# A change to a kernel

A Trainium2 kernel in raw Bass. Each change is traced through the code before it is run; then its result is given, and at the end why.

## The inputs

The reference program's inputs, by name, type and shape:

~~~text
L0_attn_x: float32 [4, 2048, 512]
L0_attn_mu_r: float32 [512]
L0_attn_mu_k: float32 [512]
L0_attn_mu_v: float32 [512]
L0_attn_wkv_w: float32 [512]
L0_attn_wkv_u: float32 [512]
L0_attn_Wr: float32 [512, 512]
L0_attn_Wk: float32 [512, 512]
L0_attn_Wv: float32 [512, 512]
L0_attn_Wo: float32 [512, 512]
L0_ffn_W1: float32 [2048, 512]
L0_ffn_W2: float32 [512, 2048]
L0_ffn_W3: float32 [2048, 512]
~~~

## The kernel

This version passes the check below.

~~~python
from contextlib import ExitStack
import concourse.bass as bass
import numpy as np
from concourse import mybir
B, T, C, H = 4, 2048, 512, 2048
P = 128
N = 512
CHUNKS = B * T // N
CHUNKS_PER_ROW = T // N
KT = C // P
TT = N // P
FT = H // P
EPS = 1e-5
START = -1e38
LAG = 2
RING = 4
W2_LOADS = 4
RAW = 4
MIX_AHEAD = 3
HID_SLOTS = 3
STATS_AT = 1
CENTRE_AT = 9
def unit_order():
    order = [(q, kt) for q in ("k", "v", "r") for kt in range(KT)]
    for j in range(FT):
        order += [("w1", j), ("w3", j)]
        if j >= LAG:
            order.append(("w2", j - LAG))
        c, behind = divmod(j - 5, 4)
        if behind == 0 and c >= 0:
            order.append(("wo", c))
    return order + [("w2", FT - 2), ("wo", KT - 1), ("w2", FT - 1)]
UNITS = unit_order()
UNIT_AT = {u: n for n, u in enumerate(UNITS)}
NU = len(UNITS)
RESIDENT = [u for u in UNITS if u[0] != "w2"][1::4]
RESIDENT_AT = {u: n for n, u in enumerate(RESIDENT)}
EARLY = RESIDENT[:4]
STREAMED = [u for u in UNITS if u not in RESIDENT_AT]
STREAMED_AT = {u: n for n, u in enumerate(STREAMED)}
TURNS = len(STREAMED) // RING
assert len(STREAMED) % RING == 0
SPLIT_AHEAD = 4
LO_BY_DVE = 14
BY_DVE, BY_POOL = UNITS[:LO_BY_DVE], UNITS[LO_BY_DVE:]
RAW_ORDER = [u for u in UNITS if u[0] != "w2"]
def in_slot(units, slot):
    return [u for u in units if u not in EARLY and UNIT_AT[u] % RING == slot]
def split_in_step(j):
    units = units_of_step(j + 1) if j else []
    soon = [u for u in units if UNIT_AT[u] - RING <= UNIT_AT[("w1", j)]]
    return soon, units[len(soon):]
def units_of_step(j):
    return [u for u in UNITS[12:] if (
        j == (u[1] if u[0] in ("w1", "w3") else min(u[1] + LAG, FT) if u[0] == "w2"
              else min(4 * u[1] + 5, FT)))]
def build(nc, x, x_t, w_units, vectors, hadamard, out):
    f32, f32r = mybir.dt.float32, mybir.dt.float32r
    ALU, ACT = mybir.AluOpType, mybir.ActivationFunctionType
    split = nc.dram_tensor("split_units", [NU, P, 2 * C], f32, kind="Internal").ap()
    token_rows = nc.dram_tensor("token_rows", [2, N], f32, kind="Internal").ap()
    half_turned = nc.dram_tensor("half_turned", [FT * P, C], f32, kind="Internal").ap()
    ctx = ExitStack()
    with ctx:
        def sb(name, shape, dt=f32, stack=ctx):
            return stack.enter_context(nc.sbuf_tensor(name, shape, dt))
        def sem(name):
            return ctx.enter_context(nc.semaphore(name))
        had = sb("had", [P, 2, P])
        vec = sb("vec", [P, 5, KT])
        one_less_mu = sb("one_less_mu", [P, 3, KT])
        decay = sb("decay", [P, KT])
        exp_w = sb("exp_w", [P, KT])
        keep = sb("keep", [P, CHUNKS + 1])
        keep3 = sb("keep3", [P, 3 * (CHUNKS + 1)])
        reset3 = sb("reset3", [P, 3 * (CHUNKS + 1)])
        half = sb("half", [P, TT])
        carry = sb("carry", [P, KT, 3])
        carry_kept = sb("carry_kept", [P, 3])
        stats = sb("stats", [P, TT, 6])
        mean_var = sb("mean_var", [P, TT, 2])
        var_eps = sb("var_eps", [P, TT])
        mean_rstd = sb("mean_rstd", [P, 2, TT])
        banks = [ctx.enter_context(nc.psum_tensor(f"bank{i}", [P, N], f32)) for i in range(4)]
        acc = [ctx.enter_context(nc.psum_tensor(f"acc{i}", [P, C], f32)) for i in range(TT)]
        xrow = sb("xrow", [P, TT, C])
        xt = sb("xt", [P, KT, N + 1])
        xs = sb("xs", [P, 2, KT, N], f32r)
        mixf = [sb(f"mixf{i}", [P, N]) for i in range(MIX_AHEAD)]
        mix = [sb(f"mix{i}", [P, 2, N], f32r) for i in range(MIX_AHEAD)]
        tok = mix[MIX_AHEAD - 1][:, :, :].bitcast(f32)
        kvr = sb("kvr", [P, 3, KT, N])
        hidf = [sb(f"hidf{i}", [P, N]) for i in range(HID_SLOTS - 1)]
        hid = [sb(f"hid{i}", [P, 2, N], f32r) for i in range(HID_SLOTS)]
        raw = [sb(f"raw{i}", [P, C]) for i in range(RAW)]
        ring = [sb(f"ring{i}", [P, 2, C], f32r) for i in range(RING)]
        res = sb("res", [P, TT, C])
        resident = [sb(f"resident{i}", [P, 2, C], f32r) for i in range(len(EARLY))]
        with ExitStack() as early:
            fly = [sb(f"fly{i}", [P, FT, C], f32, early) for i in range(2)]
        att = [sb(f"att{i}", [P, 2, N], f32r) for i in range(2)]
        tmp = [sb(f"tmp{i}", [P, N]) for i in range(7)]
        pab = sb("pab", [P, 3, N + 1])
        hidf.append(sb(f"hidf{HID_SLOTS - 1}", [P, N]))
        resident += [sb(f"resident{i}", [P, 2, C], f32r) for i in range(len(EARLY), len(RESIDENT))]
        per = {}
        def counted(name, n):
            s = sem(name)
            per[s.name] = n
            return s
        vec_loaded = sem("vec_loaded")
        had_loaded = sem("had_loaded")
        const_made = sem("const_made")
        decay_made = sem("decay_made")
        x0_loaded = [sem(f"x0_loaded{i}") for i in range(TT)]
        w2_loaded = [sem(f"w2_loaded{i}") for i in range(W2_LOADS)]
        raw_loaded = [sem(f"raw_loaded{i}") for i in range(RAW)]
        late_loaded = sem("late_loaded")
        unit_stored = [sem(f"unit_stored{i}") for i in range(RING)]
        x_loaded = counted("x_loaded", 16)
        xt_loaded = counted("xt_loaded", 16)
        tok_stored = counted("tok_stored", 16)
        tok_loaded = counted("tok_loaded", 16)
        res_loaded = counted("res_loaded", 16)
        out_stored = counted("out_stored", 16)
        slot_loaded = [counted(f"slot_loaded{i}", 16 * TURNS) for i in range(RING)]
        w2_psum = sem("w2_psum")
        w2_copied = sem("w2_copied")
        turned_stored = sem("turned_stored")
        turned_loaded = [sem(f"turned_loaded{i}") for i in range(W2_LOADS)]
        unit_hi = sem("unit_hi")
        lo_dve, lo_pool = sem("lo_dve"), sem("lo_pool")
        unit_done = counted("unit_done", NU)
        rkv_bank = counted("rkv_bank", 9)
        acc_tile = counted("acc_tile", TT - 1)
        kvr_ready = counted("kvr_ready", 12)
        mix_prev = counted("mix_prev", 12)
        mix_hi = counted("mix_hi", 12)
        xs_hi = counted("xs_hi", KT)
        wkv_exp = counted("wkv_exp", 16)
        gate_tanh = counted("gate_tanh", FT)
        hid_hi = counted("hid_hi", FT)
        att_hi = counted("att_hi", KT)
        mix_full = counted("mix_full", 12)
        mix_lo = counted("mix_lo", 12)
        xs_lo = counted("xs_lo", KT)
        exp_arg = counted("exp_arg", 16)
        hid_full = counted("hid_full", FT)
        hid_lo = counted("hid_lo", FT)
        att_full = counted("att_full", KT)
        att_lo = counted("att_lo", KT)
        out_ready = counted("out_ready", TT)
        var_ready = counted("var_ready", 1)
        xt_ready = counted("xt_ready", 2)
        shift_ready = counted("shift_ready", 1)
        vec_step = sem("vec_step")
        rstd_ready = counted("rstd_ready", 1)
        def wait(eng, s, t, k):
            value = t * per[s.name] + k
            if not isinstance(value, int) or value > 0:
                eng.wait_ge(s, value)
        def wait_unit(eng, t, unit):
            wait(eng, unit_done, t, UNIT_AT[unit] + 1)
        def wait_item(eng, t, n):
            wait(eng, unit_done, t, n + 1 if n >= 0 else n + 13 - NU)
        block = ctx.enter_context(nc.Block())
        def over_chunks(eng, chunk):
            chunk(0)
            with eng.Fori(1, CHUNKS - 1) as t:
                chunk(t)
            chunk(CHUNKS - 1)
        def is_last(t):
            return isinstance(t, int) and t == CHUNKS - 1
        def place(unit):
            return resident[RESIDENT_AT[unit]] if unit in EARLY else ring[UNIT_AT[unit] % RING]
        def source(unit):
            return fly[1][:, unit[1], :] if unit[0] == "w2" else raw[RAW_ORDER.index(unit) % RAW][:, :]
        def wait_split(eng, unit):
            if unit in BY_POOL:
                eng.wait_ge(lo_pool, BY_POOL.index(unit) + 1)
            else:
                eng.wait_ge(lo_dve, BY_DVE.index(unit) + 1)
        @block.sync
        def _(sp):
            def rows(a, t):
                return a[bass.ds(t * N, N), :].rearrange("(t p) c -> p t c", p=P)
            def load_x(t):
                wait(sp, var_ready, t - 1, 1)
                sp.dma_start(xrow[:, :, :], x[bass.ds(t * N, N), :].rearrange("(p t) c -> p t c", t=TT))\
                    .then_inc(x_loaded, 16)
            def load_x_t(t):
                wait(sp, shift_ready, t, 1)
                sp.dma_start(xt[:, :, 1:N + 1], x_t[bass.ds(t * N, N), :].rearrange("(p k) n -> p k n", k=KT))\
                    .then_inc(xt_loaded, 16)
            def store_token_rows(t):
                wait(sp, rstd_ready, t, 1)
                sp.dma_start(token_rows.rearrange("a (p t) -> p a t", t=TT), mean_rstd[:, :, :])\
                    .then_inc(tok_stored, 16)
            def load_token_rows(t):
                wait(sp, tok_stored, t, 16)
                sp.dma_start(tok[:, :, :], token_rows.partition_broadcast(P)).then_inc(tok_loaded, 16)
            def load_residual(t):
                wait(sp, out_stored, t - 1, 16)
                sp.dma_start(res[:, :, :], rows(x, t)).then_inc(res_loaded, 16)
            def store(t):
                wait(sp, out_ready, t, TT)
                sp.dma_start(rows(out, t), res[:, :, :]).then_inc(out_stored, 16)
            def load_raw(m):
                if m >= RAW:
                    wait_split(sp, RAW_ORDER[m - RAW])
                name, i = RAW_ORDER[m]
                sp.dma_start(raw[m % RAW][:, :], w_units[name][i]).then_inc(raw_loaded[m % RAW], 16)
            def wait_stored(unit):
                slot = UNIT_AT[unit] % RING
                sp.wait_ge(unit_stored[slot], 16 * len(in_slot(UNITS[:UNIT_AT[unit] + 1], slot)))
            def store_half_turned():
                for i in range(W2_LOADS):
                    tiles = FT // W2_LOADS
                    sp.wait_ge(w2_copied, tiles * (i + 1))
                    sp.dma_start(half_turned[i * tiles * P:(i + 1) * tiles * P, :].rearrange("(j p) c -> p j c", p=P),
                                 fly[1][:, i * tiles:(i + 1) * tiles, :]).then_inc(turned_stored, 16)
            def load_half_turned():
                sp.wait_ge(w2_psum, FT)
                sp.wait_ge(turned_stored, 16 * W2_LOADS)
                by_row = half_turned.rearrange("(q l) c -> q l c", l=FT)
                for i in range(W2_LOADS):
                    tiles = slice(i * FT // W2_LOADS, (i + 1) * FT // W2_LOADS)
                    sp.dma_start(fly[0][:, tiles, :], by_row[:, tiles, :]).then_inc(turned_loaded[i], 16)
            def first_chunk():
                for n, unit in enumerate(UNITS):
                    wait_split(sp, unit)
                    if unit not in EARLY:
                        sp.dma_start(split[n].rearrange("p (a c) -> p a c", a=2),
                                     ring[n % RING][:, :, :].bitcast(f32)).then_inc(unit_stored[n % RING], 16)
                    if unit in RAW_ORDER and RAW_ORDER.index(unit) + RAW < len(RAW_ORDER):
                        load_raw(RAW_ORDER.index(unit) + RAW)
                    if unit == ("w1", 1):
                        load_x(1)
                    if unit == ("w1", 3):
                        load_x_t(1)
                    if unit == ("w1", 8):
                        store_token_rows(1)
                    if unit == ("w1", 9):
                        load_token_rows(1)
                    if unit == ("w1", 6):
                        load_residual(0)
            def chunk(t):
                second = isinstance(t, int) and t == 1
                for n, unit in enumerate(STREAMED):
                    if second and n < RING:
                        sp.wait_ge(unit_stored[n], 16 * len(in_slot(UNITS, n)))
                    if second:
                        wait_stored(unit)
                    if second and n < RING:
                        wait(sp, unit_done, 0, UNIT_AT[in_slot(UNITS, n)[-1]] + 1)
                    else:
                        wait(sp, unit_done, t, UNIT_AT[STREAMED[n - RING]] + 1 - (NU if n < RING else 0))
                    sp.dma_start(ring[n % RING][:, :, :].bitcast(f32),
                                 split[UNIT_AT[unit]].rearrange("p (a c) -> p a c", a=2))\
                        .then_inc(slot_loaded[n % RING], 16)
                    if second and n < len(RESIDENT) - len(EARLY):
                        late = RESIDENT[len(EARLY) + n]
                        wait_stored(late)
                        sp.dma_start(resident[len(EARLY) + n][:, :, :].bitcast(f32),
                                     split[UNIT_AT[late]].rearrange("p (a c) -> p a c", a=2))\
                            .then_inc(late_loaded, 16)
                    if n == 4 and not is_last(t):
                        load_x(t + 1)
                    if n == 13 and not is_last(t):
                        load_x_t(t + 1)
                    if n == 30 and not is_last(t):
                        store_token_rows(t + 1)
                    if n == 33 and not is_last(t):
                        load_token_rows(t + 1)
                    if n == 9:
                        store(t - 1)
                    if n == 20:
                        load_residual(t)
            for tt in range(TT):
                sp.dma_start(xrow[:, tt, :], x[0:N, :].rearrange("(p t) c -> p t c", t=TT)[:, tt, :])\
                    .then_inc(x0_loaded[tt], 16)
            sp.dma_start(vec[:, :, :], vectors).then_inc(vec_loaded, 16)
            sp.dma_start(xt[:, :, 1:N + 1], x_t[0:N, :].rearrange("(p k) n -> p k n", k=KT)).then_inc(xt_loaded, 16)
            sp.dma_start(had[:, :, :], hadamard).then_inc(had_loaded, 16)
            for i in range(W2_LOADS):
                tiles = slice(i * FT // W2_LOADS, (i + 1) * FT // W2_LOADS)
                sp.dma_start(fly[0][:, tiles, :],
                             w_units["w2"][tiles].rearrange("j p c -> p j c")).then_inc(w2_loaded[i], 16)
            for m in range(RAW):
                load_raw(m)
            store_half_turned()
            load_half_turned()
            first_chunk()
            chunk(1)
            with sp.Fori(2, CHUNKS - 1) as t:
                chunk(t)
            chunk(CHUNKS - 1)
            for tt in range(TT):
                wait(sp, out_ready, CHUNKS - 1, tt + 1)
                row = (CHUNKS - 1) * N + tt * P
                sp.dma_start(out[row:row + P, :], res[:, tt, :]).then_inc(out_stored, 16)
            wait(sp, out_stored, CHUNKS - 1, 16 * TT)
        @block.gpsimd
        def _(pool):
            def inverse_root(t):
                wait(pool, var_ready, t, 1)
                wait(pool, tok_stored, t - 1, 16)
                pool.tensor_tensor(mean_rstd[:, 1, :], var_eps[:, :], half[:, :], ALU.pow).then_inc(rstd_ready, 1)
            pool.wait_ge(const_made, 1)
            inverse_root(0)
            for i, unit in enumerate(BY_POOL):
                pool.wait_ge(unit_hi, UNIT_AT[unit] + 1)
                pool.tensor_tensor(place(unit)[:, 1, :], source(unit), place(unit)[:, 0, :].bitcast(f32),
                                   ALU.subtract).then_inc(lo_pool, 1)
                if unit == split_in_step(TT + 2)[0][-1]:
                    inverse_root(1)
            with pool.Fori(2, CHUNKS) as t:
                inverse_root(t)
        @block.tensor
        def _(pe):
            def weights(t, unit):
                if isinstance(t, int) and t == 0:
                    wait_split(pe, unit)
                    return place(unit)
                if unit in RESIDENT_AT:
                    if isinstance(t, int) and t == 1 and unit not in EARLY:
                        pe.wait_ge(late_loaded, 16 * (len(RESIDENT) - len(EARLY)))
                    return resident[RESIDENT_AT[unit]]
                n = STREAMED_AT[unit]
                wait(pe, slot_loaded[n % RING], t - 1, 16 * (n // RING + 1))
                return ring[n % RING]
            def rkv_item(t, n):
                q, kt = divmod(n, KT)
                w = weights(t, UNITS[n])
                m_in = mix[n % MIX_AHEAD]
                wait(pe, mix_hi, t, n + 1)
                wait(pe, mix_lo, t, n + 1)
                for m in range(KT):
                    if kt == 0:
                        if q == 0 and m % 2 == 0:
                            wait(pe, hid_full, t - 1, FT - 1 + m // 2)
                        elif q:
                            wait(pe, kvr_ready, t, KT * (q - 1) + m + 1)
                    col = slice(m * P, (m + 1) * P)
                    pe.matmul(banks[m][:, :], w[:, 0, col], m_in[:, 0, :], start=kt == 0, stop=False)
                    pe.matmul(banks[m][:, :], w[:, 1, col], m_in[:, 0, :], start=False, stop=False)
                    last = pe.matmul(banks[m][:, :], w[:, 0, col], m_in[:, 1, :], start=False,
                                     stop=kt == KT - 1)
                    if m == KT - 1:
                        last.then_inc(unit_done, 1)
                    elif kt == KT - 1:
                        last.then_inc(rkv_bank, 1)
            def up(t, j):
                b = 2 * (j % 2)
                if j == 0:
                    wait(pe, kvr_ready, t, 10)
                    wait(pe, xs_hi, t, KT)
                    wait(pe, xs_lo, t, KT)
                elif j == 1:
                    wait(pe, kvr_ready, t, 12)
                else:
                    wait(pe, hid_full, t, j - 1)
                for n, name in enumerate(("w1", "w3")):
                    w = weights(t, (name, j))
                    for kt in range(KT):
                        col = slice(kt * P, (kt + 1) * P)
                        pe.matmul(banks[b + n][:, :], w[:, 0, col], xs[:, 0, kt, :], start=kt == 0, stop=False)
                        pe.matmul(banks[b + n][:, :], w[:, 1, col], xs[:, 0, kt, :], start=False, stop=False)
                        last = pe.matmul(banks[b + n][:, :], w[:, 0, col], xs[:, 1, kt, :], start=False,
                                         stop=kt == KT - 1)
                    last.then_inc(unit_done, 1)
            def down(t, unit, a, first=False, final=False):
                w = weights(t, unit)
                for tt in range(TT):
                    col = slice(tt * P, (tt + 1) * P)
                    if first and isinstance(t, int) and t == 0:
                        pe.wait_ge(w2_copied, 2 * FT - TT + tt + 1)
                    elif first:
                        wait(pe, out_ready, t - 1, tt + 1)
                    pe.matmul(acc[tt][:, :], a[:, 0, col], w[:, 0, :], start=first, stop=False)
                    pe.matmul(acc[tt][:, :], a[:, 1, col], w[:, 0, :], start=False, stop=False)
                    last = pe.matmul(acc[tt][:, :], a[:, 0, col], w[:, 1, :], start=False, stop=final)
                    if tt == TT - 1:
                        last.then_inc(unit_done, 1)
                    elif final:
                        last.then_inc(acc_tile, 1)
            def ffn_down(t, j):
                wait(pe, hid_hi, t, j + 1)
                wait(pe, hid_lo, t, j + 1)
                down(t, ("w2", j), hid[j % HID_SLOTS], first=j == 0, final=j == FT - 1)
            def att_down(t, c):
                wait(pe, att_hi, t, c + 1)
                wait(pe, att_lo, t, c + 1)
                down(t, ("wo", c), att[c % 2])
            def turn_across_tiles():
                for j in range(FT):
                    pe.wait_ge(turned_loaded[j * W2_LOADS // FT], 16)
                    pe.wait_ge(w2_copied, FT + j + 1 - TT)
                    pe.matmul(acc[j % TT][:, :], had[:, 1, :], fly[0][:, j, :], start=True, stop=True)\
                        .then_inc(w2_psum, 1)
            def chunk(t):
                for n in range(12):
                    rkv_item(t, n)
                if isinstance(t, int) and t == 0:
                    turn_across_tiles()
                for j in range(FT):
                    up(t, j)
                    if j >= LAG:
                        ffn_down(t, j - LAG)
                    if j >= 5 and j % 4 == 1:
                        att_down(t, (j - 5) // 4)
                ffn_down(t, FT - 2)
                att_down(t, KT - 1)
                ffn_down(t, FT - 1)
            pe.wait_ge(had_loaded, 16)
            for j in range(FT):
                pe.wait_ge(w2_loaded[j * W2_LOADS // FT], 16)
                if j >= TT:
                    pe.wait_ge(w2_copied, j + 1 - TT)
                pe.matmul(acc[j % TT][:, :], had[:, 0, :], fly[0][:, j, :], start=True, stop=True).then_inc(w2_psum, 1)
            over_chunks(pe, chunk)
        @block.scalar
        def _(act):
            def mix_first(t, n):
                q, kt = divmod(n, KT)
                if n == 0:
                    wait(act, shift_ready, t, 1)
                if q == 0 and kt % 2 == 0:
                    wait(act, xt_ready, t, kt // 2 + 1)
                wait(act, mix_lo, t, n + 1 - MIX_AHEAD)
                act.activation(mixf[n % MIX_AHEAD][:, :], xt[:, kt, 0:N], ACT.Copy,
                               scale=one_less_mu[:, q, kt:kt + 1]).then_inc(mix_prev, 1)
            def mix_second(t, n):
                wait(act, mix_full, t, n + 1)
                wait_item(act, t, n - MIX_AHEAD)
                act.activation(mix[n % MIX_AHEAD][:, 0, :], mixf[n % MIX_AHEAD][:, :],
                               ACT.Copy).then_inc(mix_hi, 1)
            def evacuate(t, q):
                for m in range(KT):
                    if m < KT - 1:
                        wait(act, rkv_bank, t, 3 * q + m + 1)
                    else:
                        wait_item(act, t, 4 * q + 3)
                    if q == 0 and m == 0:
                        wait(act, att_full, t - 1, KT)
                    act.activation(kvr[:, q, m, :], banks[m][:, :], ACT.Tanh if q == 2 else ACT.Copy,
                                   scale=0.5 if q == 2 else 1.0).then_inc(kvr_ready, 1)
            def split_hi(unit):
                n = UNIT_AT[unit]
                if unit[0] == "w2":
                    act.wait_ge(w2_copied, FT + unit[1] + 1)
                else:
                    m = RAW_ORDER.index(unit)
                    act.wait_ge(raw_loaded[m % RAW], 16 * (m // RAW + 1))
                before = in_slot(UNITS[:n], n % RING)
                if unit not in EARLY and before:
                    act.wait_ge(unit_done, UNIT_AT[before[-1]] + 1)
                    act.wait_ge(unit_stored[n % RING], 16 * len(before))
                act.activation(place(unit)[:, 0, :], source(unit), ACT.Copy).then_inc(unit_hi, 1)
            def exponentials(t, c):
                for i, a in enumerate((0, 1, 4, 5)):
                    wait(act, exp_arg, t, 4 * c + i + 1)
                    act.activation(tmp[a][:, :], tmp[a][:, :], ACT.Exp).then_inc(wkv_exp, 1)
            def xs_first(kt):
                act.activation(xs[:, 0, kt, :], xt[:, kt, 1:N + 1], ACT.Copy).then_inc(xs_hi, 1)
            def chunk(t):
                first = isinstance(t, int) and t == 0
                if not first:
                    wait(act, unit_done, t, UNIT_AT[("w3", FT - 1)] + 1 - NU)
                    for kt in range(KT):
                        xs_first(kt)
                mix_first(t, MIX_AHEAD)
                for n in range(12):
                    if n % KT == KT - 1:
                        evacuate(t, n // KT)
                    if n + MIX_AHEAD < 12:
                        mix_second(t, n + MIX_AHEAD)
                    if n + MIX_AHEAD + 1 < 12:
                        mix_first(t, n + MIX_AHEAD + 1)
                    if first and n < 10:
                        split_hi(UNITS[n + SPLIT_AHEAD])
                if first:
                    for unit in units_of_step(1):
                        split_hi(unit)
                    act.wait_ge(turned_stored, 16 * W2_LOADS)
                    for i in range(FT):
                        act.wait_ge(w2_psum, FT + i + 1)
                        act.activation(fly[1][:, i, :], acc[i % TT][:, :], ACT.Copy).then_inc(w2_copied, 1)
                else:
                    exponentials(t, 0)
                for j in range(FT):
                    f = hidf[j % HID_SLOTS]
                    wait_unit(act, t, ("w1", j))
                    wait(act, hid_lo, t, j + 1 - HID_SLOTS)
                    act.activation(f[:, :], banks[2 * (j % 2)][:, :], ACT.Tanh, scale=0.5)\
                        .then_inc(gate_tanh, 1)
                    if first:
                        for unit in split_in_step(j)[0]:
                            split_hi(unit)
                        if j == 0:
                            exponentials(t, 0)
                    wait(act, hid_full, t, j + 1)
                    wait(act, unit_done, t, UNIT_AT[("w2", (j - HID_SLOTS) % FT)] + 1
                         - (NU if j < HID_SLOTS else 0))
                    act.activation(hid[j % HID_SLOTS][:, 0, :], f[:, :], ACT.Copy).then_inc(hid_hi, 1)
                    if first:
                        for unit in split_in_step(j)[1]:
                            split_hi(unit)
                    c, stage = divmod(j + 1, 4)
                    if stage == 0 and c < KT:
                        exponentials(t, c)
                    if stage == 3:
                        wait(act, att_full, t, c + 1)
                        wait(act, unit_done, t, UNIT_AT[("wo", (c - 2) % KT)] + 1 - (NU if c < 2 else 0))
                        act.activation(att[c % 2][:, 0, :], tmp[6][:, :], ACT.Copy).then_inc(att_hi, 1)
                if not is_last(t):
                    mix_first(t + 1, 0)
                    for n in range(MIX_AHEAD):
                        if n + 1 < MIX_AHEAD:
                            mix_first(t + 1, n + 1)
                        mix_second(t + 1, n)
            act.wait_ge(vec_loaded, 16)
            act.activation(exp_w[:, :], vec[:, 3, :], ACT.Exp).then_inc(decay_made, 1)
            act.wait_ge(decay_made, 1)
            act.activation(decay[:, :], exp_w[:, :], ACT.Copy, scale=-1.0).then_inc(decay_made, 1)
            act.wait_ge(const_made, 2)
            wait(act, rstd_ready, 0, 1)
            act.dma_start(token_rows.rearrange("a (p t) -> p a t", t=TT), mean_rstd[:, :, :])\
                .then_inc(tok_stored, 16)
            wait(act, tok_stored, 0, 16)
            act.dma_start(tok[:, :, :], token_rows.partition_broadcast(P)).then_inc(tok_loaded, 16)
            mix_first(0, 0)
            for j in range(FT):
                act.wait_ge(w2_psum, j + 1)
                act.activation(fly[1][:, j, :], acc[j % TT][:, :], ACT.Copy,
                               scale=0.5 / float(np.sqrt(H))).then_inc(w2_copied, 1)
                if j < MIX_AHEAD:
                    if j + 1 < MIX_AHEAD:
                        mix_first(0, j + 1)
                    mix_second(0, j)
                elif 4 <= j < 4 + KT:
                    xs_first(j - 4)
                elif 4 + KT <= j < 4 + KT + SPLIT_AHEAD:
                    split_hi(UNITS[j - 4 - KT])
            over_chunks(act, chunk)
        @block.vector
        def _(dve):
            steps = [0, 0]
            def step(ins):
                steps[0] += 1
                ins.then_inc(vec_step, 1)
                return steps[0]
            def wait_step(base, k):
                dve.wait_ge(vec_step, base + k)
            def token_stats(t, tt):
                if isinstance(t, int) and t == 0:
                    dve.wait_ge(x0_loaded[tt], 16)
                elif tt == 0:
                    wait(dve, x_loaded, t - 1, 16)
                return step(dve.bn_stats(stats[:, tt, :], xrow[:, tt, :]))
            def token_mean_var(tt):
                return step(dve.bn_aggr(mean_var[:, tt, :], stats[:, tt, :]))
            def add_eps(t, base, ready):
                wait_step(base, ready)
                wait(dve, tok_stored, t - 1, 16)
                copied = step(dve.tensor_copy(mean_rstd[:, 0, :], mean_var[:, :, 0]))
                wait_step(base, copied)
                dve.tensor_scalar(var_eps[:, :], mean_var[:, :, 1], EPS, None, ALU.add).then_inc(var_ready, 1)
            def centre(t, pair):
                if pair == 0:
                    wait(dve, xt_loaded, t, 16)
                    wait(dve, tok_loaded, t, 16)
                x2 = xt[:, 2 * pair:2 * pair + 2, 1:N + 1]
                return step(dve.tensor_tensor(x2, x2, tok[:, 0:1, :].broadcast_to([P, 2, N]), ALU.subtract))
            def scale(t, pair, base, centred):
                wait_step(base, centred)
                x2 = xt[:, 2 * pair:2 * pair + 2, 1:N + 1]
                dve.tensor_tensor(x2, x2, tok[:, 1:2, :].broadcast_to([P, 2, N]), ALU.mult).then_inc(xt_ready, 1)
            def mix_item(t, n):
                q, kt = divmod(n, KT)
                f = mixf[n % MIX_AHEAD]
                wait(dve, mix_prev, t, n + 1)
                dve.scalar_tensor_tensor(f[:, :], xt[:, kt, 1:N + 1], vec[:, q, kt:kt + 1], f[:, :],
                                         ALU.mult, ALU.add).then_inc(mix_full, 1)
            def mix_rest(t, n):
                f, m = mixf[n % MIX_AHEAD], mix[n % MIX_AHEAD]
                wait(dve, mix_hi, t, n + 1)
                dve.tensor_tensor(m[:, 1, :], f[:, :], m[:, 0, :].bitcast(f32), ALU.subtract)\
                    .then_inc(mix_lo, 1)
            def mix_items(t, first, end):
                mix_item(t, first)
                for n in range(first + 1, end):
                    mix_item(t, n)
                    mix_rest(t, n - 1)
                mix_rest(t, end - 1)
            def xs_rest(t, kt):
                wait(dve, xs_hi, t, kt + 1)
                dve.tensor_tensor(xs[:, 1, kt, :], xt[:, kt, 1:N + 1],
                                  xs[:, 0, kt, :].bitcast(f32), ALU.subtract).then_inc(xs_lo, 1)
            def shift(t):
                dve.tensor_scalar(xt[:, :, 0:1], xt[:, :, N:N + 1],
                                  keep[:, bass.ds(t, 1)], None, ALU.mult).then_inc(shift_ready, 1)
            def wkv(t, base, c, stage, at):
                k, v, th = (kvr[:, q, c, :] for q in range(3))
                before = [pab[:, i, 0:N] for i in range(3)]
                after = [pab[:, i, 1:N + 1] for i in range(3)]
                w, u = decay[:, c:c + 1], vec[:, 4, c:c + 1]
                if stage == 0:
                    if c == 0:
                        wait(dve, kvr_ready, t, 12)
                    step(dve.tensor_copy(pab[:, :, 0], carry[:, c, :]))
                    top = step(dve.tensor_tensor_scan(after[0], w.to_broadcast([P, N]), k,
                                                      carry[:, c, 0:1], ALU.add, ALU.max))
                    wait_step(base, top)
                    dve.scalar_tensor_tensor(tmp[0][:, :], before[0], w, after[0], ALU.add,
                                             ALU.subtract).then_inc(exp_arg, 1)
                    peak = step(dve.scalar_tensor_tensor(tmp[3][:, :], k, u, before[0], ALU.add, ALU.max))
                    dve.tensor_tensor(tmp[1][:, :], k, after[0], ALU.subtract).then_inc(exp_arg, 1)
                    wait_step(base, peak)
                    dve.tensor_tensor(tmp[4][:, :], before[0], tmp[3][:, :], ALU.subtract).then_inc(exp_arg, 1)
                    dve.scalar_tensor_tensor(tmp[5][:, :], k, u, tmp[3][:, :], ALU.add,
                                             ALU.subtract).then_inc(exp_arg, 1)
                elif stage == 1:
                    wait(dve, wkv_exp, t, 4 * c + 4)
                    ev = step(dve.tensor_tensor(tmp[2][:, :], tmp[1][:, :], v, ALU.mult))
                    at["den"] = step(dve.tensor_tensor_scan(after[2], tmp[0][:, :], tmp[1][:, :],
                                                            carry[:, c, 2:3], ALU.mult, ALU.add))
                    wait_step(base, ev)
                    at["num"] = step(dve.tensor_tensor_scan(after[1], tmp[0][:, :], tmp[2][:, :],
                                                            carry[:, c, 1:2], ALU.mult, ALU.add))
                    at["ev"] = step(dve.tensor_tensor(tmp[3][:, :], tmp[5][:, :], v, ALU.mult))
                elif stage == 2:
                    wait_step(base, at["ev"])
                    d = step(dve.tensor_tensor(tmp[2][:, :], tmp[4][:, :], before[2], ALU.mult))
                    n = step(dve.tensor_tensor(tmp[6][:, :], tmp[4][:, :], before[1], ALU.mult))
                    wait_step(base, d)
                    at["d"] = step(dve.tensor_tensor(tmp[2][:, :], tmp[2][:, :], tmp[5][:, :], ALU.add))
                    wait_step(base, n)
                    at["n"] = step(dve.tensor_tensor(tmp[6][:, :], tmp[6][:, :], tmp[3][:, :], ALU.add))
                else:
                    wait_step(base, at["n"])
                    r = step(dve.reciprocal(tmp[2][:, :], tmp[2][:, :]))
                    kept = step(dve.tensor_tensor(carry_kept[:, :], pab[:, :, N],
                                                  keep3[:, bass.ds(t * 3 + 3, 3)], ALU.mult))
                    wait_step(base, r)
                    y = step(dve.scalar_tensor_tensor(tmp[6][:, :], tmp[6][:, :], 0.5, tmp[2][:, :],
                                                      ALU.mult, ALU.mult))
                    wait_step(base, kept)
                    step(dve.tensor_tensor(carry[:, c, :], carry_kept[:, :],
                                           reset3[:, bass.ds(t * 3 + 3, 3)], ALU.add))
                    wait_step(base, y)
                    dve.scalar_tensor_tensor(tmp[6][:, :], th, 1.0, tmp[6][:, :], ALU.add,
                                             ALU.mult).then_inc(att_full, 1)
            def att_rest(t, c):
                wait(dve, att_hi, t, c + 1)
                dve.tensor_tensor(att[c % 2][:, 1, :], tmp[6][:, :], att[c % 2][:, 0, :].bitcast(f32),
                                  ALU.subtract).then_inc(att_lo, 1)
            def split_lo(unit):
                dve.wait_ge(unit_hi, UNIT_AT[unit] + 1)
                dve.tensor_tensor(place(unit)[:, 1, :], source(unit), place(unit)[:, 0, :].bitcast(f32),
                                  ALU.subtract).then_inc(lo_dve, 1)
            def chunk(t):
                steps[0] = 0
                first = isinstance(t, int) and t == 0
                base = t * STEPS + steps[1]
                at = {}
                if not first:
                    wait_step(base, 0)
                mix_item(t, MIX_AHEAD)
                for n in range(MIX_AHEAD, 12):
                    if n + 1 < 12:
                        mix_item(t, n + 1)
                    mix_rest(t, n)
                    if n == 10 and not first:
                        for kt in range(KT):
                            xs_rest(t, kt)
                    if first:
                        split_lo(UNITS[n + SPLIT_AHEAD - MIX_AHEAD])
                if first:
                    split_lo(UNITS[LO_BY_DVE - 1])
                    dve.wait_ge(w2_psum, 2 * FT)
                if not is_last(t):
                    wait(dve, mix_full, t, 12)
                    wait(dve, xs_lo, t, KT)
                    shift(t + 1)
                wkv(t, base, 0, 0, at)
                for j in range(FT):
                    f, h, b = hidf[j % HID_SLOTS], hid[j % HID_SLOTS], 2 * (j % 2)
                    wait(dve, gate_tanh, t, j + 1)
                    g = step(dve.scalar_tensor_tensor(f[:, :], f[:, :], 1.0, banks[b][:, :], ALU.add, ALU.mult))
                    wait_unit(dve, t, ("w3", j))
                    wait_step(base, g)
                    dve.tensor_tensor(f[:, :], f[:, :], banks[b + 1][:, :], ALU.mult).then_inc(hid_full, 1)
                    c, stage = divmod(j + 1, 4)
                    if stage == 0:
                        att_rest(t, c - 1)
                    if c < KT:
                        wkv(t, base, c, stage, at)
                    if not is_last(t):
                        if STATS_AT < j <= STATS_AT + TT:
                            at["mean_var"] = token_mean_var(j - STATS_AT - 1)
                        if STATS_AT <= j < STATS_AT + TT:
                            token_stats(t + 1, j - STATS_AT)
                        if j == STATS_AT + TT + 1:
                            add_eps(t + 1, base, at["mean_var"])
                        if j in (CENTRE_AT, CENTRE_AT + 2):
                            at["centred"] = centre(t + 1, (j - CENTRE_AT) // 2)
                        if j in (CENTRE_AT + 1, CENTRE_AT + 3):
                            scale(t + 1, (j - CENTRE_AT) // 2, base, at["centred"])
                    wait(dve, hid_hi, t, j + 1)
                    dve.tensor_tensor(h[:, 1, :], f[:, :], h[:, 0, :].bitcast(f32), ALU.subtract)\
                        .then_inc(hid_lo, 1)
                if not is_last(t):
                    mix_items(t + 1, 0, MIX_AHEAD)
                wait(dve, res_loaded, t, 16)
                for tt in range(TT):
                    if tt < TT - 1:
                        wait(dve, acc_tile, t, tt + 1)
                    else:
                        wait(dve, unit_done, t, NU)
                    dve.tensor_tensor(res[:, tt, :], res[:, tt, :], acc[tt][:, :], ALU.add)\
                        .then_inc(out_ready, 1)
                if not is_last(t):
                    assert steps[0] == STEPS, steps
            dve.memset(half[:, :], -0.5).then_inc(const_made, 1)
            for table, value in ((keep, 1.0), (keep3, 1.0), (reset3, 0.0), (carry, 0.0)):
                at0 = step(dve.memset(table[:], value))
            wait_step(0, at0)
            rows = CHUNKS_PER_ROW
            step(dve.memset(keep[:, 0:CHUNKS + 1:rows], 0.0))
            step(dve.memset(keep3[:, :].rearrange("p (s a) -> p s a", a=3)[:, 0:CHUNKS + 1:rows, :], 0.0))
            step(dve.memset(reset3[:, :].rearrange("p (s a) -> p s a", a=3)[:, 0:CHUNKS + 1:rows, 0], START))
            step(dve.memset(carry[:, :, 0], START))
            for tt in range(TT):
                wait_step(0, token_stats(0, tt))
                done = token_mean_var(tt)
            add_eps(0, 0, done)
            dve.wait_ge(vec_loaded, 16)
            dve.tensor_scalar(one_less_mu[:, :, :], vec[:, 0:3, :], -1.0, 1.0, ALU.mult, ALU.add)\
                .then_inc(const_made, 1)
            dve.wait_ge(decay_made, 2)
            dve.memset(xt[:, :, 0], 0.0).then_inc(shift_ready, 1)
            for pair in range(2):
                scale(0, pair, 0, centre(0, pair))
            steps[1] = steps[0]
            mix_items(0, 0, MIX_AHEAD)
            for kt in range(KT):
                xs_rest(0, kt)
            for unit in UNITS[:SPLIT_AHEAD]:
                split_lo(unit)
            over_chunks(dve, chunk)
STEPS = 15 * KT + FT + 2 * TT + 3
def _square_units(w):
    return np.ascontiguousarray(w.T).reshape(KT, P, C)
def _up_units(w):
    return np.ascontiguousarray(w.reshape(P, FT, KT, P).transpose(1, 3, 2, 0)).reshape(FT, P, KT * P)
def kernel(L0_attn_x, L0_attn_mu_r, L0_attn_mu_k, L0_attn_mu_v, L0_attn_wkv_w, L0_attn_wkv_u,
           L0_attn_Wr, L0_attn_Wk, L0_attn_Wv, L0_attn_Wo, L0_ffn_W1, L0_ffn_W2, L0_ffn_W3):
    import concourse.bacc as bacc
    from concourse.bass_utils import run_bass_kernel_spmd
    weights = {
        "k": _square_units(np.asarray(L0_attn_Wk)), "v": _square_units(np.asarray(L0_attn_Wv)),
        "r": _square_units(np.asarray(L0_attn_Wr)), "wo": _square_units(np.asarray(L0_attn_Wo)),
        "w1": _up_units(np.asarray(L0_ffn_W1)), "w3": _up_units(np.asarray(L0_ffn_W3)),
        "w2": np.ascontiguousarray(np.asarray(L0_ffn_W2).T).reshape(FT, P, C),
    }
    vectors = np.stack([np.asarray(v).reshape(KT, P).T for v in
                        (L0_attn_mu_k, L0_attn_mu_v, L0_attn_mu_r, L0_attn_wkv_w, L0_attn_wkv_u)], axis=1)
    hadamard = [np.ones((1, 1), np.float32)]
    while len(hadamard[-1]) < P:
        hadamard.append(np.block([[hadamard[-1], hadamard[-1]], [hadamard[-1], -hadamard[-1]]]))
    across_tiles = np.kron(hadamard[int(np.log2(FT))], np.eye(P // FT))
    arrays = {
        "x": np.ascontiguousarray(np.asarray(L0_attn_x).reshape(B * T, C)),
        "x_t": np.ascontiguousarray(np.asarray(L0_attn_x).reshape(CHUNKS, N, KT, P).transpose(0, 3, 2, 1))
               .reshape(B * T, C),
        "vectors": np.ascontiguousarray(vectors),
        "hadamard": np.ascontiguousarray(np.stack([hadamard[-1], across_tiles], axis=1), np.float32),
    } | {f"units_{n}": w for n, w in weights.items()}
    nc = bacc.Bacc("TRN2", target_bir_lowering=False, num_devices=1)
    ap = {n: nc.dram_tensor(n, a.shape, mybir.dt.from_np(a.dtype), kind="ExternalInput").ap()
          for n, a in arrays.items()}
    out = nc.dram_tensor("out", (B * T, C), mybir.dt.float32, kind="ExternalOutput").ap()
    build(nc, ap["x"], ap["x_t"], {n: ap[f"units_{n}"] for n in weights}, ap["vectors"], ap["hadamard"], out)
    r = run_bass_kernel_spmd(nc, [arrays], core_ids=[0])
    return r.results[0]["out"].reshape(B, T, C)
~~~

## The check

Each version is built for the chip and then run in the instruction-level simulator with its race detector on. The run must end, and the outputs must be finite and agree with the reference within bounds. A version can fail by a data race, a semaphore race, a deadlock, NaN or inf, wrong values, a read of memory that it has not written, or a refusal by the build. The simulator fills memory that was never written with NaN and refuses most reads of bytes that still belong to an earlier tile. The race detector takes semaphore waits and drains, with what follows from them, as order. Queue order serves between TensorE's matmuls and transposes, except in the row-tile case below; on another engine it does not order a compute instruction's write after an earlier compute instruction's read, whatever the distance. It also counts as data races, when nothing orders them, two engines on one PSUM bank and 32-partition quadrant, reads included; two matmuls from different row tiles of one tiling mode into one bank and quadrant; and two Pool instructions in which different Q7 cores both read or both write the same 16 partitions, the cores being counted from each operand's start partition. A wait on an engine's compute instruction covers its earlier compute instructions. Most reads of SBUF or PSUM bytes last written under another tensor's name are refused, padding included.

## Change 1, to the kernel above

~~~diff
--- before.py
+++ after.py
@@ -83,26 +83,27 @@
         mean_rstd = sb("mean_rstd", [P, 2, TT])
         banks = [ctx.enter_context(nc.psum_tensor(f"bank{i}", [P, N], f32)) for i in range(4)]
         acc = [ctx.enter_context(nc.psum_tensor(f"acc{i}", [P, C], f32)) for i in range(TT)]
-        xrow = sb("xrow", [P, TT, C])
-        xt = sb("xt", [P, KT, N + 1])
-        xs = sb("xs", [P, 2, KT, N], f32r)
-        mixf = [sb(f"mixf{i}", [P, N]) for i in range(MIX_AHEAD)]
-        mix = [sb(f"mix{i}", [P, 2, N], f32r) for i in range(MIX_AHEAD)]
-        tok = mix[MIX_AHEAD - 1][:, :, :].bitcast(f32)
-        kvr = sb("kvr", [P, 3, KT, N])
-        hidf = [sb(f"hidf{i}", [P, N]) for i in range(HID_SLOTS - 1)]
-        hid = [sb(f"hid{i}", [P, 2, N], f32r) for i in range(HID_SLOTS)]
-        raw = [sb(f"raw{i}", [P, C]) for i in range(RAW)]
-        ring = [sb(f"ring{i}", [P, 2, C], f32r) for i in range(RING)]
-        res = sb("res", [P, TT, C])
-        resident = [sb(f"resident{i}", [P, 2, C], f32r) for i in range(len(EARLY))]
         with ExitStack() as early:
             fly = [sb(f"fly{i}", [P, FT, C], f32, early) for i in range(2)]
         att = [sb(f"att{i}", [P, 2, N], f32r) for i in range(2)]
         tmp = [sb(f"tmp{i}", [P, N]) for i in range(7)]
         pab = sb("pab", [P, 3, N + 1])
-        hidf.append(sb(f"hidf{HID_SLOTS - 1}", [P, N]))
-        resident += [sb(f"resident{i}", [P, 2, C], f32r) for i in range(len(EARLY), len(RESIDENT))]
+        hidf = [sb("hidf0", [P, N])]
+        resident = [sb(f"resident{i}", [P, 2, C], f32r) for i in range(len(EARLY), len(RESIDENT))]
+        sb("rest_of_fly", [P, C])
+        resident = [sb(f"resident{i}", [P, 2, C], f32r) for i in range(len(EARLY))] + resident
+        ring = [sb(f"ring{i}", [P, 2, C], f32r) for i in range(RING)]
+        xs = sb("xs", [P, 2, KT, N], f32r)
+        mix = [sb(f"mix{i}", [P, 2, N], f32r) for i in range(MIX_AHEAD)]
+        tok = mix[MIX_AHEAD - 1][:, :, :].bitcast(f32)
+        hid = [sb(f"hid{i}", [P, 2, N], f32r) for i in range(HID_SLOTS)]
+        hidf += [sb(f"hidf{i}", [P, N]) for i in range(1, HID_SLOTS)]
+        xrow = sb("xrow", [P, TT, C])
+        xt = sb("xt", [P, KT, N + 1])
+        mixf = [sb(f"mixf{i}", [P, N]) for i in range(MIX_AHEAD)]
+        kvr = sb("kvr", [P, 3, KT, N])
+        raw = [sb(f"raw{i}", [P, C]) for i in range(RAW)]
+        res = sb("res", [P, TT, C])
         per = {}
         def counted(name, n):
             s = sem(name)
~~~

### Trace

1. The diff has one hunk, all of it allocation order in SBUF.
   - `xrow`, `xt`, `xs`, `mixf`, `mix`, `tok`, `kvr`, `hid`, `raw`, `ring`, `res` and the early residents move from before `fly` to after the overlay.
   - `hidf0` replaces `hidf2` in the overlay, directly after `pab`.
   - Late residents keep their place after that, and `rest_of_fly` [P, C] is new.
   - The lists `hidf` and `resident` are rebuilt. No PSUM bank, semaphore or instruction changes.

2. List order. `hidf = [sb("hidf0"...)]`, then `hidf += ... range(1, HID_SLOTS)` gives hidf0, hidf1, hidf2. The late list holds resident4 to resident11, and the next line puts resident0 to resident3 in front of it. `resident[RESIDENT_AT[unit]]` and `resident[len(EARLY) + n]` therefore still name the same tensors: 48 units outside w2, every fourth, make 12 residents, 4 of them early. `tok` follows `mix`, and nothing between uses it. The indices agree.

3. Overlay size. `fly` takes 2 x 16 x 512 x 4 = 65536 bytes per partition and is released when `early` closes. From the same base, att takes 0..8192, tmp 8192..22528, pab (3 x 513 x 4 = 6156) 22528..28684, hidf0 28684..30732 and eight late residents 30732..63500. Does anything used early now lie on the tail of fly[1]? `rest_of_fly` takes 63500..65548, 12 bytes past the end of `fly`. Any padding moves it further up, so the tail stays covered. resident0, the first tensor after it, starts outside `fly`. That matters because the early residents are written by `split_hi` in chunk 0 while fly[1] is live.

4. Total space. Constants: 1024+80+48+16+16+68+204+204+16+48+12+96+32+16+32 = 1912. The moved group: 8192+8208+16384+6144+12288+24576+4096+12288+8192+16384+8192+16384 = 141328. Before, with 65536 for `fly`: 208776. After, with 65548: 208788. The Trainium skill's SBUF page gives about 208 KiB usable, which leaves about 4,000 bytes. Padding of some tens of bytes on fifteen small tensors fits.

5. hidf0 on fly[0]. fly[0] covers 0..32768, so hidf0 lies wholly inside it. hidf2 was first written at j=2; hidf0 is written at j=0. Can that write meet a read of fly[0]? The writer is `act.activation(f[:, :], banks[2 * (j % 2)]...)`, after `wait_unit(act, t, ("w1", j))`, with value 12+1 = 13 at j=0. PE's chunk 0 runs twelve rkv items, then `turn_across_tiles()`, then `up(t, 0)`, whose w1 matmul makes unit_done 13. The sixteen reads of `fly[0][:, j, :]` are earlier on PE, and matmuls complete in program order by the Trainium skill's TensorE page. ACT has also waited `w2_psum` up to 2 x 16 = 32 before its evacuations. The read is closed twice over.

6. The DMA writes into fly[0] from `load_half_turned`: PE waits `turned_loaded[i]` at 16 on all four before those matmuls, so they precede hidf0 through the same chain. The first DMA loads are covered by `w2_loaded`. hidf0 is written across [P, N] by the tanh before DVE reads it after `gate_tanh` 1, so no byte of it is read under the name `fly`.

7. The other overlays. att, tmp, pab and late residents have their old offsets. DVE's first writes to pab and tmp follow `dve.wait_ge(w2_psum, 2 * FT)`. The late residents reach into fly[1]; their DMAs run in `chunk(1)` after `first_chunk` has called `wait_split` for every unit, the last w2 unit included, so all ACT and Pool reads of fly[1] are finished. ACT's hi write precedes Pool's lo through `unit_hi`. These close.

8. Tensors now on fresh bytes: hidf1, hidf2, ring, xs, mix and the early residents no longer share with anything, and each keeps its first writer. `rest_of_fly` is never accessed. Every tensor starts at partition 0, and every size is a multiple of 4 bytes, so fp32 element alignment holds for matmul, ACT and Pool operands. Pool reads only SBUF.

9. Weighing: the riskiest new access is the tanh write into hidf0 at j=0, two steps earlier than the former occupant. `wait_unit(act, t, ("w1", j))`, behind `turn_across_tiles()` on PE, closes it. The tail of fly[1] is closed by `rest_of_fly` with 12 bytes over. No fault remains, so the forecast is a pass.

Verdict before the run: it passes the check (chance of passing: 94 in 100).

### Result

The version passed the check. It also gave the right result on a Trainium2 chip.

## Why change 1 passed

A near version failed with a data race:

~~~text
RaceCondition: Single-core race (core 0)
WRITE(fly1) without proper synchronization with prior op READ(resident0) which is DVE instruction #37, but this WRITE is only synchronized with DVE instructions through #29.
Prior Instruction I-5269 : DVE TensorTensor wait:S[unit_hi]>=2 out=[dt.float32r@resident0_set+512:[[1024, 128], [1, 512]]] in=[dt.float32@raw1_set:[[512, 128], [1, 512]], dt.float32@resident0_set:[[1024, 128], [1, 512]]] op=AluOpType.subtract  update:S[lo_dve]++1
[cut]
~~~

From that version to this one:

~~~diff
--- before.py
+++ after.py
@@ -91,4 +91,5 @@
         hidf = [sb("hidf0", [P, N])]
         resident = [sb(f"resident{i}", [P, 2, C], f32r) for i in range(len(EARLY), len(RESIDENT))]
+        sb("rest_of_fly", [P, C])
         resident = [sb(f"resident{i}", [P, 2, C], f32r) for i in range(len(EARLY))] + resident
         ring = [sb(f"ring{i}", [P, 2, C], f32r) for i in range(RING)]
~~~

Without `sb("rest_of_fly", [P, C])` the overlay ends too early. att (8192 bytes), tmp (14336), pab (6156), hidf0 (2048) and eight late residents (32768) come to 63500 bytes per partition, while the two `fly` buffers take 65536. resident0 would then start 2036 bytes before the end of `fly[1]`, inside its last tile, which begins at 63488.

The near version's message shows that overlap. DVE instruction I-5269 reads `resident0` after `unit_hi` reaches 2, and a WRITE of `fly1` is ordered only with DVE through #29, not with that read at #37. The writer is not named. It is likely ACT's first-pass `act.activation(fly[1][:, j, :], ...)` at j = 15: `split_hi` fills resident0 at j = 9 of the same loop, and the j = 15 write has no wait on `lo_dve`.

The added 2048 bytes take the sum from 63500 to 65548, padding not counted, so resident0 starts past `fly`. The rule comes from the code's allocation order together with the message: a tensor in use while a `fly` buffer is live must lie outside that buffer.

hidf0, now inside `fly[0]`, is protected by `wait_unit(act, t, ("w1", j))`, which follows `turn_across_tiles()` on PE.

The trace in hindsight. The forecast was right. Step 3 decided it, finding 63500 against 65536 and the 12 bytes over. The recounted totals of step 4 hold: 1912, 141328 and 208788 bytes.

Step 3 is false in "the early residents are written by `split_hi` in chunk 0": resident0, unit index 1, is written before chunk 0, at j = 9 of ACT's first `fly[1]` loop; only the other three are written in chunk 0. Step 8 is false in "no longer share with anything" for hidf1, ring, xs, mix and the early residents: they stood before `fly` and never shared; only hidf2 did.

The pass settles the doubts over padding in step 4 and hidf0 in step 5.

To carry over. When SBUF tensors are reordered around a released region that is overlaid, add up the overlay in bytes and check that every tensor allocated after the overlay and used while the old buffers are live starts past their end.
